# A change to a kernel

A Trainium2 kernel in raw Bass. Each change is traced through the code before it is run; then its result is given, and at the end why.

## The inputs

From the reference program:

~~~python
kernel_name = 'mk_hybrid_d1_jaxref_r8_f5af06'
~~~

The reference program's inputs, by name, type and shape:

~~~text
L0_attn_a_x: float32 [8, 512, 128]
L0_attn_a_norm_w: float32 [128]
L0_attn_a_Wq: float32 [128, 128]
L0_attn_a_Wk: float32 [128, 128]
L0_attn_a_Wv: float32 [128, 128]
L0_attn_a_Wqf: float32 [8, 16]
L0_attn_a_Wkf: float32 [8, 16]
L0_attn_a_Wout: float32 [256, 128]
L0_attn_b_xk: float32 [4, 128, 128]
L0_attn_b_xv: float32 [4, 128, 128]
L0_attn_b_time_decay: float32 [128, 1]
L0_attn_b_time_first: float32 [128, 1]
L0_attn_b_time_mix_k: float32 [1, 1, 128]
L0_attn_b_time_mix_v: float32 [1, 1, 128]
L0_attn_b_time_mix_r: float32 [1, 1, 128]
L0_attn_b_Wk: float32 [128, 128]
L0_attn_b_Wv: float32 [128, 128]
L0_attn_b_Wr: float32 [128, 128]
L0_attn_b_Wo: float32 [128, 128]
L0_ffn_router_w: float32 [128, 8]
L0_ffn_router_b: float32 [8]
L0_ffn_w1: float32 [8, 128, 1024]
L0_ffn_w2: float32 [8, 512, 128]
~~~

## The kernel

This version passes the check below. Parts that the changes do not touch are left out, as marked.

~~~python
import concourse.bass as bass
from concourse import mybir
from contextlib import ExitStack
F32 = mybir.dt.float32
BF16 = mybir.dt.bfloat16
I32 = mybir.dt.int32
U32 = mybir.dt.uint32
ALU = mybir.AluOpType
ACT = mybir.ActivationFunctionType
AX = mybir.AxisListType
P = 128
B = 8
T = 512
TPB = T // P
NT = B * TPB
H = 16
HD = P // H
FEAT = 16
WIN = 64
NW = T // WIN
NP = H // 2
PARTS = 3
ROWS = 6 * HD
BIAS = 2 * ROWS
SROWS = BIAS + 2 * PARTS
NEG = -1.0e30
# ... lines 27 to 32 stand in the diff
EPS_LIN = 1e-6
EPS_RWKV = 1e-8
K_CLAMP = 60.0
PRODUCTS = [(0, 0), (0, 1), (0, 2), (1, 0), (1, 1), (2, 0)]
class Chain:
    def __init__(self, engine, sem):
        self.engine, self.sem, self.base, self.n = engine, sem, 0, 0
    def at(self, base):
        self.base, self.n = base, 0
    def link(self, ins):
        self.n += 1
        ins.then_inc(self.sem, 1)
        self.engine.wait_ge(self.sem, self.base + self.n)
def layernorm_stats(nc, ch, x, stats, mv):
# ... lines 47 to 49 left out
    for t in range(NT):
        last = nc.vector.bn_aggr(mv[:, t, :], stats[:, t, :])
    return last
def build(nc, x_in, norm_w, Wq, Wk, Wv, Wqf, Wkf, Wout, xk_in, xv_in, time_decay, time_first,
          mix_k, mix_v, mix_r, Wk_b, Wv_b, Wr_b, Wo_b, router_w, router_b, w1, w2, out):
    x_tiles = x_in.rearrange("b (t p) d -> p (b t) d", p=P)
    out_tiles = out.rearrange("b (t p) d -> p (b t) d", p=P)
# ... lines 57 to 64 stand in the diff
        X = sb("X", [P, NT, P])
        ident = sb("ident", [P, P])
        identb = sb("identb", [P, P], BF16)
        mv = sb("mv", [P, NT, 2])
        rstd = sb("rstd", [P, NT])
        stats = sb("stats", [P, NT, 6])
        half = sb("half", [P, NT])
        slot_idx = sb("slot_idx", [P, NT], U32)
        expert = sb("expert", [1, SLOTS], I32)
        pmax = sb("pmax", [P, NT])
        build_prep(nc, x_tiles, norm_w, Wq, Wk, Wv, Wqf, Wkf, X, ident, identb, mv, rstd, stats, half,
                   parts_dram, v_dram)
# ... lines 77 to 96 stand in the diff
    NL = 4 * len(LIN)
    NU = NL + 4
    LOADS = 6 * len(PRODUCTS) + 1
    with ExitStack() as ctx:
        def sb(name, shape, dt=F32):
            return ctx.enter_context(nc.sbuf_tensor(name, shape, dt))
        def sem(name):
            return ctx.enter_context(nc.semaphore(name))
        def both(name):
            return [sem(name + "_even"), sem(name + "_odd")]
        sc = ctx.enter_context(nc.psum_tensor("scores", [P, 2, 1024], F32))
        acc = ctx.enter_context(nc.psum_tensor("acc", [P, 2, 2, T], F32))
# ... lines 109 to 122 left out
        loaded, nm_stored, nm_loaded = both("loaded"), both("negmax_stored"), both("negmax_loaded")
        vpad_s = both("vpad_ready")
        zero_s, const_s, pch, vch = sem("zeroed"), sem("consts"), sem("pool_steps"), sem("dve_steps")
        masked_s = sem("lin_masked")
        sp_go, pool_go, pe_go = sem("sp_goes"), sem("pool_goes"), sem("pe_goes")
        mjob, tjob, ujob = sem("max_scores"), sem("max_transposed"), sem("scores_ready")
        maxed, split_s, exped, pv_s = sem("max_done"), sem("negmax_ready"), sem("weights_ready"), sem("unit_summed")
        norm_s = (sem("lin_normalised"), sem("win_normalised"))
        block = ctx.enter_context(nc.Block())
        @block.sync
        def _(sp):
            sp.wait_ge(zero_s, 1)
            with sp.Fori(0, B // 2) as i:
                for u in range(2):
                    b = i * 2 + u
                    sp.wait_ge(pv_s, b * NU)
                    sp.sem_inc(sp_go, 1)
                    sp.wait_ge(vpad_s[u], i * 4)
                    sp.sem_inc(sp_go, 1)
                    for hh in range(2):
                        for c, (kp, qp) in enumerate(PRODUCTS):
                            lo = hh * ROWS + c * HD
                            for dst, which, part in ((qs[u][lo:lo + HD, hh, :, :], 0, qp),
                                                     (ks[u][lo:lo + HD, :, WIN:], 1, kp),
                                                     (k2s[u][lo:lo + HD, :, :], 2, kp)):
                                sp.dma_start(dst, parts_dram[which, bass.ds(b, 1), part, 64 * hh:64 * hh + 64, :]
                                             .rearrange("b (h d) t -> (b d) h t", d=HD)).then_inc(loaded[u], 16)
                    sp.dma_start(v[u][:], v_dram[bass.ds(b, 1)].rearrange("b p w n -> p (b w) n")).then_inc(loaded[u], 16)
        @block.gpsimd
        def _(pool):
# ... lines 153 to 157 left out
            pool.sem_inc(zero_s, 1)
# ... lines 159 to 177 left out
            with pool.Fori(0, B // 2) as i:
                for u in range(2):
                    pool.wait_ge(loaded[u], i * (16 * LOADS) + 16 * LOADS)
# ... lines 181 to 249 left out
        def _(pe):
            pe.wait_ge(const_s, 5)
            pe.sem_inc(pv_s, NU)
            def lin_scores(u, j, slot, a):
                p = j + 4 * a
                for kc, col in LIN[slot]:
                    for hh in range(2):
                        at = T * hh + col
                        mm = nc.tensor.matmul(sc[:, a, at:at + T - P * kc], k2s[u][:, p, P * kc:P * kc + P],
                                              qs[u][0:BIAS, hh, p, P * kc:], start=True, stop=True)
                return mm
            def win_scores(u, j, a):
                p = j + 4 * a
                for f in range(2):
# ... lines 264 to 266 left out
                    for w in range(4 * f, 4 * f + 4):
                        mm = nc.tensor.matmul(sc[:, a, P * w:P * w + P], ks[u][:, p, WIN * w:WIN * w + P],
# ... lines 269 to 271 left out
            def sums(u, n):
# ... lines 273 to 279 left out
                for x, (w, col, width, at) in enumerate(todo):
                    for which in range(2):
                        for a in range(2):
                            for hh in range(2):
                                g = a + 2 * hh
                                lhsT = ones[:, j, :] if which else vpad[u][:, w, g, j, :]
                                mm = nc.tensor.matmul(acc[32 * g:32 * g + 32, k, which, col:col + width], lhsT,
# ... lines 287 to 290 left out
            with pe.Fori(0, B // 2) as i:
                for u in range(2):
                    b = i * 2 + u
                    pe.wait_ge(loaded[u], i * (16 * LOADS) + 16 * LOADS)
                    pe.wait_ge(exped, i * (4 * NU) + 2 * u * NU)
                    for m in range(NP):
                        if m >= 2:
                            pe.wait_ge(maxed, i * (2 * NP) + u * NP + m - 1)
                        for f in range(2):
# ... lines 300 to 302 left out
                            for w in range(4 * f, 4 * f + 4):
                                for hh in range(2):
                                    mm = nc.tensor.matmul(sc[WIN * hh:WIN * hh + WIN, m % 2, P * w:P * w + P],
# ... lines 306 to 308 left out
                        mm.then_inc(mjob, 1)
                    pe.wait_ge(maxed, i * (2 * NP) + u * NP + NP)
                    pe.sem_inc(pe_go, 1)
                    nc.tensor.transpose(sc[0:NP * NW, 1, 0:P], mx[:, u, :, :].rearrange("p m w -> p (m w)"), ident[:])\
                        .then_inc(tjob, 1)
                    for n in range(NU + 1):
# ... lines 315 to 326 left out
                        if n >= 1:
# ... lines 328 to 334 left out
                                pe.wait_ge(masked_s, i * (4 * NL) + 2 * u * NL + 2 * m + 2)
                            else:
                                pe.wait_ge(exped, i * (4 * NU) + 2 * u * NU + 2 * m + 2)
                            mm = sums(u, m)
                            mm.then_inc(pv_s, 1)
# ... lines 340 to 357 stand in the diff
            for b in range(B):
                if b >= 2:
                    pe.wait_ge(add_s, b - 1)
                for t in range(TPB):
                    for k in range(2):
                        mm = nc.tensor.matmul(ps[:, b % 2, P * t:P * t + P], Y[:, b, k, P * t:P * t + P], wo[:, k, :],
                                              start=k == 0, stop=k == 1)
# ... lines 365 to 371 stand in the diff
                nc.vector.tensor_tensor(x, ps[:, b % 2, :], x, ALU.add).then_inc(add_s, 1)
def norm_scale(nc, pool, ch, mv, rstd, half):
    ch.link(nc.gpsimd.tensor_scalar(rstd[:], mv[:, :, 1], EPS_LN, None, ALU.add))
    return nc.gpsimd.tensor_tensor(rstd[:], rstd[:], half[:], ALU.pow)
def build_route(nc, name, X, xn, ident, mv, rstd, stats, half, router_w, router_b, slot_idx, expert, pmax,
                xs_dram, weights):
    with ExitStack() as ctx:
        def sb(n, shape, dt=F32):
            return ctx.enter_context(nc.sbuf_tensor(f"{name}_{n}", shape, dt))
        def sem(n):
            return ctx.enter_context(nc.semaphore(f"{name}_{n}"))
        trp = ctx.enter_context(nc.psum_tensor(f"{name}_trp", [P, 2, T], F32))
        logit_ps = ctx.enter_context(nc.psum_tensor(f"{name}_logit_ps", [P, NT, E], F32))
        cnt_ps = ctx.enter_context(nc.psum_tensor(f"{name}_cnt_ps", [P, 2, 512], F32))
        xT = sb("xT", [P, 2, T])
# ... lines 387 to 392 left out
        before, oneb = sb("before", [P, P], BF16), sb("oneb", [P, P], BF16)
        ones = sb("ones", [P, E * NT])
        tot, cum, place = (sb(n, [P, E, NT]) for n in ("tot", "cum", "place"))
        count, tiles, end, off = (sb(n, [P, E]) for n in ("count", "tiles", "end", "off"))
        steps = sb("steps", [P, NT])
        slotno = sb("slotno", [1, SLOTS])
        ended, past = sb("ended", [1, SLOTS, E]), sb("past", [1, SLOTS])
        slotf = sb("slotf", [P, NT])
# ... lines 401 to 406 stand in the diff
        block = ctx.enter_context(nc.Block())
        @block.sync
        def _(sp):
            sp.dma_start(rw[:], router_w).then_inc(r_in, 16)
            sp.dma_start(rb[:], router_b.partition_broadcast(P)).then_inc(r_in, 16)
# ... lines 412 to 418 stand in the diff
        def _(pool):
            ch = Chain(pool, pch)
            ch.link(nc.gpsimd.memset(before[:], 1.0))
            nc.gpsimd.affine_select(out=before[:], in_=before[:], compare_op=ALU.is_gt, fill=0.0, base=0,
                                    pattern=[[1, P]], channel_multiplier=-1).then_inc(const_s, 1)
            nc.gpsimd.memset(oneb[:], 1.0).then_inc(const_s, 1)
            nc.gpsimd.memset(ones[:], 1.0).then_inc(const_s, 1)
            nc.gpsimd.iota(weight[:], [[-1, E]], base=E, channel_multiplier=0,
                           allow_small_or_imprecise_dtypes=True).then_inc(const_s, 1)
            nc.gpsimd.iota(steps[:], [[P, NT]], base=0, channel_multiplier=0,
                           allow_small_or_imprecise_dtypes=True).then_inc(const_s, 1)
            ch.link(nc.gpsimd.iota(slotno[:], [[1, SLOTS]], base=0, channel_multiplier=0,
# ... lines 431 to 436 stand in the diff
                                             in_=xn[:, t, :], in_offset=None).then_inc(sorted_s, 16)
            pool.wait_ge(sorted_s, 16 * NT)
        @block.scalar
        def _(act):
            for b in range(B):
                act.wait_ge(tr_s, b + 1)
                if b >= 2:
                    act.wait_ge(logit_s, b - 1)
                nc.scalar.activation(xT[:, b % 2, :], trp[:, b % 2, :], ACT.Copy).then_inc(xT_s, 1)
            act.wait_ge(shift_s, 1)
            nc.scalar.activation(ex[:], ex[:], ACT.Exp).then_inc(exp_s, 1)
        @block.tensor
        def _(pe):
            pe.wait_ge(r_in, 32)
            for b in range(B + 1):
                if b < B:
                    pe.wait_ge(xn_s, b + 1)
# ... lines 454 to 460 stand in the diff
                    for t in range(TPB):
                        mm = nc.tensor.matmul(logit_ps[:, TPB * (b - 1) + t, :], xT[:, (b - 1) % 2, P * t:P * t + P],
                                              rw[:], start=True, stop=True)
                    mm.then_inc(logit_s, 1)
            pe.wait_ge(hot_s, 1)
            pe.wait_ge(const_s, 2)
            h = hotb[:].rearrange("p e t -> p (e t)")
            nc.tensor.matmul(cnt_ps[:, 0, 0:E * NT], before[:], h, start=True, stop=True).then_inc(cnt_s, 1)
            nc.tensor.matmul(cnt_ps[:, 1, 0:E * NT], oneb[:], h, start=True, stop=True).then_inc(cnt_s, 1)
        @block.vector
        def _(dve):
            V = nc.vector
            ch = Chain(dve, vch)
            layernorm_stats(nc, ch, X, stats, mv).then_inc(stat_s, 1)
# ... lines 475 to 481 stand in the diff
            dve.wait_ge(const_s, 5)
            wide = [P, NT, E]
            ch.link(V.tensor_tensor(logit[:], logit_ps[:], rb[:].unsqueeze(1).broadcast_to(wide), ALU.add))
            ch.link(V.tensor_reduce(best[:], logit[:], AX.X, ALU.max))
            top = best[:].unsqueeze(2).broadcast_to(wide)
            V.tensor_tensor(ex[:], logit[:], top, ALU.subtract).then_inc(shift_s, 1)
            ch.link(V.tensor_tensor(eq[:], logit[:], top, ALU.is_equal))
            ch.link(V.tensor_tensor(cand[:], eq[:], weight[:].unsqueeze(1).broadcast_to(wide), ALU.mult))
            ch.link(V.tensor_reduce(total[:], cand[:], AX.X, ALU.max))
            ch.link(V.tensor_tensor(hot[:].rearrange("p e t -> p t e"), cand[:], total[:].unsqueeze(2).broadcast_to(wide),
                                    ALU.is_equal))
            V.tensor_copy(hotb[:], hot[:]).then_inc(hot_s, 1)
# ... lines 494 to 499 stand in the diff
                                         tot[:].rearrange("p e t -> p (e t)"), 0.0, ALU.mult, ALU.add))
            ch.link(V.tensor_reduce(count[:], tot[:], AX.X, ALU.add))
            ch.link(V.tensor_tensor(place[:], count[:].unsqueeze(2).broadcast_to([P, E, NT]),
                                    steps[:].unsqueeze(1).broadcast_to([P, E, NT]), ALU.is_gt))
            ch.link(V.tensor_reduce(tiles[:], place[:], AX.X, ALU.add))
# ... lines 505 to 514 left out
            ch.link(V.tensor_reduce(slotf[:], place[:].rearrange("p e t -> p t e"), AX.X, ALU.add))
            V.tensor_copy(slot_idx[:], slotf[:]).then_inc(slot_s, 1)
            dve.wait_ge(pch, 2)
            ch.link(V.tensor_tensor(ended[:], slotno[:].unsqueeze(2).broadcast_to([1, SLOTS, E]),
                                    end[0:1, :].unsqueeze(1).broadcast_to([1, SLOTS, E]), ALU.is_ge))
# ... lines 520 to 636 stand in the diff
        def sb(n, shape, dt=F32):
            return ctx.enter_context(nc.sbuf_tensor(f"rwkv_{n}", shape, dt))
        def sem(n):
            return ctx.enter_context(nc.semaphore(f"rwkv_{n}"))
        ps = ctx.enter_context(nc.psum_tensor("rwkv_ps", [P, 2, 3, T], F32))
        ops = ctx.enter_context(nc.psum_tensor("rwkv_out", [P, 2, T], F32))
# ... lines 643 to 649 left out
        xT = sb("xT", [P, B, 1 + T])
# ... lines 651 to 653 left out
        w_in, tr_s, wT_s, w_s, stat_s, scale_s, xn_s, xtr_s, xT_s = (sem(n) for n in (
            "loaded", "w_transposed", "wT_ready", "w_ready", "stats_done", "scales_done", "xn_ready", "x_transposed",
            "xT_ready"))
        k_s, v_s, r_s, kmin_s, kc_s, er_s, o_s, out_s, add_s, pch, vch, ach, lam_s = (sem(n) for n in (
            "k_psum", "v_psum", "r_psum", "k_clamped", "k_exp", "r_exp", "o_ready", "out_psum", "added", "pool_steps",
            "dve_steps", "act_steps", "lam_ready"))
        block = ctx.enter_context(nc.Block())
        @block.sync
        def _(sp):
            for k, w in enumerate((Wk_b, Wv_b, Wr_b, Wo_b)):
                sp.dma_start(wraw[:, k, :], w).then_inc(w_in, 16)
            for k, m in enumerate((mix_k, mix_v, mix_r)):
                sp.dma_start(mix[:, k:k + 1], m.rearrange("a b c -> c (a b)")).then_inc(w_in, 16)
            sp.dma_start(td[:], time_decay).then_inc(w_in, 16)
            sp.dma_start(tf[:], time_first).then_inc(w_in, 16)
        @block.gpsimd
        def _(pool):
            ch = Chain(pool, pch)
            pool.wait_ge(stat_s, 1)
            norm_scale(nc, pool, ch, mv, rstd, half).then_inc(scale_s, 1)
        @block.scalar
        def _(act):
            ch = Chain(act, ach)
            act.wait_ge(w_in, 16 * 9)
            ch.link(nc.scalar.activation(etd[:], td[:], ACT.Exp))
            nc.scalar.activation(etf[:], tf[:], ACT.Exp).then_inc(lam_s, 1)
            nc.scalar.activation(lam[:], etd[:], ACT.Exp, scale=-1.0).then_inc(lam_s, 1)
            for b in range(B):
                act.wait_ge(xtr_s, b + 1)
                nc.scalar.activation(xT[:, b, 1:], ops[:, b % 2, :], ACT.Copy).then_inc(xT_s, 1)
            with act.Fori(0, B // 2) as i:
                for u in range(2):
                    b = i * 2 + u
                    act.wait_ge(kmin_s, b + 1)
                    act.wait_ge(o_s, i * 2)
                    nc.scalar.activation(kc[:, u, :], kmin[:, u, :], ACT.Exp).then_inc(kc_s, 1)
                    act.wait_ge(r_s, b + 1)
                    nc.scalar.activation(er[:, u, :], ps[:, u, 2, :], ACT.Exp, scale=-1.0).then_inc(er_s, 1)
        @block.tensor
        def _(pe):
            pe.wait_ge(w_in, 16 * 9)
            for k in range(4):
                tr = nc.tensor.transpose(ps[:, 0, 0, P * k:P * k + P], wraw[:, k, :], ident[:])
            tr.then_inc(tr_s, 1)
            for b in range(B):
                pe.wait_ge(xn_s, b + 1)
# ... lines 700 to 706 stand in the diff
            with pe.Fori(0, B // 2) as i:
                for u in range(2):
                    b = i * 2 + u
                    pe.wait_ge(o_s, i * 2)
# ... lines 711 to 716 left out
                    pe.wait_ge(add_s, i * 2)
                    for t in range(TPB):
                        mm = nc.tensor.matmul(ops[:, u, P * t:P * t + P], o[:, u, P * t:P * t + P], wT[:, 3, :],
                                              start=True, stop=True)
                    mm.then_inc(out_s, 1)
        @block.vector
        def _(dve):
            V = nc.vector
            ch = Chain(dve, vch)
            V.memset(xT[:, :, 0], 0.0)
            V.memset(sk[:, :, 0], 0.0)
            V.memset(sv[:, :, 0], 0.0)
            V.memset(onew[:], 1.0)
            layernorm_stats(nc, ch, X, stats, mv).then_inc(stat_s, 1)
# ... lines 731 to 737 stand in the diff
            dve.wait_ge(tr_s, 1)
            ch.link(V.tensor_copy(wT[:].rearrange("p k n -> p (k n)"), ps[:, 0, 0, :]))
            for k in range(3):
                V.tensor_scalar(wcur[:, k, :], wT[:, k, :], mix[:, k:k + 1], None, ALU.mult)
                w = V.tensor_scalar(wold[:, k, :], wT[:, k, :], old[:, k:k + 1], None, ALU.mult)
# ... lines 743 to 745 left out
            first = ch.n
            per = 8
            with dve.Fori(0, B // 2) as i:
                ch.at(i * (2 * per) + first)
                for u in range(2):
# ... lines 751 to 765 left out
                    dve.wait_ge(out_s, i * 2)
                    V.tensor_tensor(o[:, u, :], num[:], rd[:], ALU.mult).then_inc(o_s, 1)
                    dve.wait_ge(out_s, b + 1)
                    x = X[:, bass.ds(b * TPB, TPB), :].rearrange("p t d -> p (t d)")
                    V.tensor_tensor(x, ops[:, u, :], x, ALU.add).then_inc(add_s, 1)
                    assert ch.n - n0 == per
def build_prep(nc, x_tiles, norm_w, Wq, Wk, Wv, Wqf, Wkf, X, ident, identb, mv, rstd, stats, half,
               parts_dram, v_dram):
    with ExitStack() as ctx:
        def sb(name, shape, dt=F32):
            return ctx.enter_context(nc.sbuf_tensor(name, shape, dt))
        def sem(name):
            return ctx.enter_context(nc.semaphore(name))
        ps = ctx.enter_context(nc.psum_tensor("prep_ps", [P, 8, 512], F32))
# ... lines 780 to 795 left out
        x_in_s, w_in_s = sem("x_loaded"), sem("w_loaded")
        const_s, pch, vch = sem("consts"), sem("pool_steps"), sem("dve_steps")
        stat_s, scale_s = sem("stats_done"), sem("scales_done")
        feat_ps, feat_s = sem("feat_psum"), sem("feat_done")
        hn_s, hnT_s, hT_s = sem("hn_ready"), sem("hnT_psum"), sem("hT_ready")
        q_s, k_s, kT_s, k2_s, v_s = (sem("q_psum"), sem("k_psum"), sem("kT_ready"), sem("k2_psum"),
                                     sem("v_psum"))
        part1_s, split_s, vs_s = sem("first_part"), sem("split_done"), sem("v_ready")
        stored = [sem("stored_even"), sem("stored_odd")]
        block = ctx.enter_context(nc.Block())
        @block.sync
        def _(sp):
            for q in range(4):
                sp.dma_start(X[:, 8 * q:8 * q + 8, :], x_tiles[:, 8 * q:8 * q + 8, :]).then_inc(x_in_s, 16)
            for dst, src in ((wq, Wq), (wk, Wk), (wv, Wv)):
                sp.dma_start(dst[:], src).then_inc(w_in_s, 16)
            sp.dma_start(nw[:], norm_w.rearrange("(p a) -> p a", a=1)).then_inc(w_in_s, 16)
            with nc.allow_non_contiguous_dma("128 numbers"):
                sp.dma_start(wqfT[:], Wqf.rearrange("d f -> f d")).then_inc(w_in_s, 16)
                sp.dma_start(wkfT[:], Wkf.rearrange("d f -> f d")).then_inc(w_in_s, 16)
            with sp.Fori(0, B // 2) as i:
                for u in range(2):
                    b = i * 2 + u
                    sp.wait_ge(split_s, i * 6 + 3 * u + 3)
                    for n in range(3):
                        sp.dma_start(parts_dram[n, bass.ds(b, 1)].rearrange("b c p t -> p (b c) t"), parts[:, u, n])\
                            .then_inc(stored[u], 16)
                    sp.wait_ge(vs_s, i * 4 + 2 * u + 2)
                    sp.dma_start(v_dram[bass.ds(b, 1)].rearrange("b p w n -> p (b w) n"), vs[:, u]).then_inc(stored[u], 16)
            for u in range(2):
                sp.wait_ge(stored[u], 16 * 4 * B // 2)
        @block.gpsimd
        def _(pool):
# ... lines 829 to 833 left out
            nc.gpsimd.affine_select(out=ident[:], in_=ident[:], compare_op=ALU.not_equal, fill=1.0,
                                    base=0, pattern=[[-1, P]], channel_multiplier=1)
# ... lines 836 to 854 left out
        def _(act):
            with act.Fori(0, B // 2) as i:
                for u in range(2):
                    act.wait_ge(hnT_s, i * 2 + u + 1)
                    nc.scalar.activation(hT[:, u, WIN:], ps[:, 0, :], ACT.Copy).then_inc(hT_s, 1)
                    act.wait_ge(k_s, i * 2 + u + 1)
                    nc.scalar.activation(kT[:, u, :], ps[:, 2, :], ACT.Copy).then_inc(kT_s, 1)
                    act.wait_ge(stored[u], i * (16 * 4))
                    act.wait_ge(q_s, i * 2 + u + 1)
                    nc.scalar.activation(parts[:, u, 0, 0, :], ps[:, 1, :], ACT.Copy).then_inc(part1_s, 1)
                    nc.scalar.activation(parts[:, u, 1, 0, :], ps[:, 2, :], ACT.Copy).then_inc(part1_s, 1)
                    act.wait_ge(k2_s, i * 2 + u + 1)
                    nc.scalar.activation(parts[:, u, 2, 0, :], ps[:, 3, :], ACT.Copy).then_inc(part1_s, 1)
                    for q in range(2):
                        act.wait_ge(v_s, i * 4 + 2 * u + q + 1)
                        nc.scalar.activation(vs[:, u, 4 * q:4 * q + 4, :], ps[:, 4 + q, :], ACT.Copy).then_inc(vs_s, 1)
# ... lines 871 to 931 left out
def kernel(**inputs):
# ... lines 933 to 938 left out
    for name in _INS:
        a = _np.ascontiguousarray(inputs[name])
        arrays[f"in_{name}_dram"] = a
        args.append(nc.dram_tensor(f"in_{name}_dram", a.shape, _mybir.dt.from_np(a.dtype), kind="ExternalInput").ap())
# ... lines 943 to 946 left out
~~~

## The check

Each version is built for the chip and then run in the instruction-level simulator with its race detector on. The run must end, and the outputs must be finite and agree with the reference within bounds. A version can fail by a data race, a semaphore race, a deadlock, NaN or inf, wrong values, a read of memory that it has not written, or a refusal by the build. The simulator fills memory that was never written with NaN and refuses most reads of bytes that still belong to an earlier tile.

## Change 1, to the kernel above

~~~diff
--- before.py
+++ after.py
@@ -27,6 +27,7 @@
 E = 8
 FFN = 512
 KF = FFN // P
+ROW = P + 4
 SLOTS = NT + E - 1
 EPS_LN = 1e-5
 EPS_RMS = 1e-6
@@ -57,8 +58,8 @@
     parts_dram = nc.dram_tensor("parts_dram", (3, B, PARTS, P, T), BF16).ap()
     v_dram = nc.dram_tensor("v_dram", (B, P, NW, P), F32).ap()
     negmax_dram = nc.dram_tensor("negmax_dram", (B, 2, PARTS, NP * NW, WIN), BF16).ap()
-    xs_dram = nc.dram_tensor("xs_dram", (SLOTS * P, P), F32).ap()
-    ys_dram = nc.dram_tensor("ys_dram", (SLOTS * P, P), F32).ap()
+    xs_dram = {name: nc.dram_tensor(f"{name}_xs_dram", (SLOTS * P, ROW), F32).ap() for name in ("ffn1", "ffn2")}
+    y_dram = nc.dram_tensor("y_dram", ((NT + SLOTS) * P, P), F32).ap()
     with ExitStack() as ctx:
         def sb(name, shape, dt=F32):
             return ctx.enter_context(nc.sbuf_tensor(name, shape, dt))
@@ -77,20 +78,21 @@
         with nc.sbuf_tensor("Y", [P, B, 2, T], F32) as Y:
             build_attention(nc, ident, identb, Y, parts_dram, v_dram, negmax_dram)
             build_outproj(nc, X, Y, Wout, xs_dram)
-        w1s = sb("w1s", [P, E, 2 * FFN])
+        w1s = sb("w1s", [P, E, 2, FFN])
         w2s = sb("w2s", [P, E, KF, P])
-        xn = sb("xn", [P, NT, P])
+        xn = sb("xn", [P, NT, ROW])
+        yg = sb("yg", [P, NT, P])
         first = (w1, w2, w1s, w2s)
         for name in ("ffn1", "ffn2"):
             build_route(nc, name, X, xn, ident, mv, rstd, stats, half, router_w, router_b, slot_idx, expert, pmax,
-                        xs_dram, first)
-            build_experts(nc, name, ident, w1s, w2s, expert, xs_dram, ys_dram)
+                        xs_dram[name], first)
+            build_experts(nc, name, ident, w1s, w2s, expert, xs_dram[name], y_dram)
             if name == "ffn1":
-                build_combine(nc, name, X, xn, slot_idx, pmax, ys_dram, None)
+                build_combine(nc, name, X, yg, y_dram, None)
                 build_rwkv(nc, X, xn, ident, mv, rstd, stats, half, time_decay, time_first, mix_k, mix_v, mix_r,
                            Wk_b, Wv_b, Wr_b, Wo_b)
             else:
-                build_combine(nc, name, X, xn, slot_idx, pmax, ys_dram, out_tiles)
+                build_combine(nc, name, X, yg, y_dram, out_tiles)
             first = None
 def build_attention(nc, ident, identb, Y, parts_dram, v_dram, negmax_dram):
     LIN = [[(0, 0)], [(1, 0)], [(2, 0), (3, 2 * P)]]
@@ -340,18 +342,24 @@
 def build_outproj(nc, X, Y, Wout, xs_dram):
     with ExitStack() as ctx:
         wo = ctx.enter_context(nc.sbuf_tensor("wo", [P, 2, P], F32))
-        zero = ctx.enter_context(nc.sbuf_tensor("zero", [P, P], F32))
+        empty = ctx.enter_context(nc.sbuf_tensor("empty", [P, SLOTS, ROW], F32))
         ps = ctx.enter_context(nc.psum_tensor("out_ps", [P, 2, T], F32))
-        w_in, zero_s, cleared, out_s, add_s = (ctx.enter_context(nc.semaphore(n)) for n in (
-            "wout_loaded", "zero_tile", "slots_cleared", "out_psum", "out_added"))
+        w_in, memset_s, zero_s, cleared, out_s, add_s = (ctx.enter_context(nc.semaphore(n)) for n in (
+            "wout_loaded", "empty_zeroed", "empty_tile", "slots_cleared", "out_psum", "out_added"))
         block = ctx.enter_context(nc.Block())
+        @block.gpsimd
+        def _(pool):
+            nc.gpsimd.memset(empty[:], 0.0).then_inc(memset_s, 1)
+            pool.wait_ge(memset_s, 1)
+            nc.gpsimd.iota(empty[:, :, P].bitcast(U32), [[P, SLOTS]], base=NT * P, channel_multiplier=1).then_inc(zero_s, 1)
         @block.sync
         def _(sp):
             sp.dma_start(wo[:], Wout.rearrange("(k p) n -> p k n", k=2)).then_inc(w_in, 16)
             sp.wait_ge(zero_s, 1)
-            sp.dma_start(xs_dram.rearrange("(s p) d -> p s d", p=P),
-                         zero[:].unsqueeze(1).broadcast_to([P, SLOTS, P])).then_inc(cleared, 16)
-            sp.wait_ge(cleared, 16)
+            for xs in xs_dram.values():
+                sp.dma_start(xs.rearrange("(s p) d -> p s d", p=P),
+                             empty[:]).then_inc(cleared, 16)
+            sp.wait_ge(cleared, 32)
         @block.tensor
         def _(pe):
             pe.wait_ge(w_in, 16)
@@ -365,7 +373,6 @@
                 mm.then_inc(out_s, 1)
         @block.vector
         def _(dve):
-            nc.vector.memset(zero[:], 0.0).then_inc(zero_s, 1)
             for b in range(B):
                 dve.wait_ge(out_s, b + 1)
                 x = X[:, TPB * b:TPB * b + TPB, :].rearrange("p t d -> p (t d)")
@@ -401,6 +408,7 @@
         r_in, w_in, stat_s, scale_s, xn_s, tr_s, xT_s, logit_s = (sem(n) for n in (
             "router_loaded", "weights_loaded", "stats_done", "scales_done", "xn_ready", "xn_transposed", "xT_ready",
             "logits_ready"))
+        fill_s = sem("rows_filled")
         const_s, pch, vch, shift_s, exp_s, hot_s, cnt_s, slot_s, sorted_s = (sem(n) for n in (
             "consts", "pool_steps", "dve_steps", "logits_shifted", "exp_done", "hot_ready", "counts_ready",
             "slots_ready", "sorted"))
@@ -412,7 +420,7 @@
             if weights:
                 w1, w2, w1s, w2s = weights
                 for e in range(E):
-                    sp.dma_start(w1s[:, e, :], w1[e]).then_inc(w_in, 16)
+                    sp.dma_start(w1s[:, e, :, :].rearrange("p a n -> p (a n)"), w1[e]).then_inc(w_in, 16)
                     sp.dma_start(w2s[:, e, :, :], w2[e].rearrange("(k p) n -> p k n", p=P)).then_inc(w_in, 16)
                 sp.wait_ge(w_in, 32 * E)
         @block.gpsimd
@@ -431,6 +439,9 @@
                                    allow_small_or_imprecise_dtypes=True))
             pool.wait_ge(stat_s, 1)
             norm_scale(nc, pool, ch, mv, rstd, half).then_inc(scale_s, 1)
+            nc.gpsimd.iota(xn[:, :, P].bitcast(U32), [[P, NT]], base=0, channel_multiplier=1).then_inc(fill_s, 1)
+            nc.gpsimd.memset(xn[:, :, P + 2:], 0.0).then_inc(fill_s, 1)
+            pool.wait_ge(fill_s, 2)
             pool.wait_ge(slot_s, 1)
             for t in range(NT):
                 nc.gpsimd.indirect_dma_start(out=xs_dram, out_offset=bass.IndirectOffsetOnAxis(ap=slot_idx[:, t:t + 1], axis=0),
@@ -454,7 +465,7 @@
                     if b >= 2:
                         pe.wait_ge(xT_s, b - 1)
                     for t in range(TPB):
-                        tr = nc.tensor.transpose(trp[:, b % 2, P * t:P * t + P], xn[:, TPB * b + t, :], ident[:])
+                        tr = nc.tensor.transpose(trp[:, b % 2, P * t:P * t + P], xn[:, TPB * b + t, 0:P], ident[:])
                     tr.then_inc(tr_s, 1)
                 if b:
                     pe.wait_ge(xT_s, b)
@@ -475,7 +486,7 @@
             dve.wait_ge(scale_s, 1)
             for b in range(B):
                 for t in range(TPB * b, TPB * b + TPB):
-                    k = V.tensor_scalar(xn[:, t, :], X[:, t, :], mv[:, t, 0:1], rstd[:, t:t + 1], ALU.subtract, ALU.mult)
+                    k = V.tensor_scalar(xn[:, t, 0:P], X[:, t, :], mv[:, t, 0:1], rstd[:, t:t + 1], ALU.subtract, ALU.mult)
                 k.then_inc(xn_s, 1)
             dve.wait_ge(logit_s, B)
             dve.wait_ge(r_in, 32)
@@ -494,6 +505,7 @@
             dve.wait_ge(exp_s, 1)
             ch.link(V.tensor_reduce(total[:], ex[:], AX.X, ALU.add))
             ch.link(V.reciprocal(pmax[:], total[:]))
+            ch.link(V.tensor_copy(xn[:, :, P + 1], pmax[:]))
             dve.wait_ge(cnt_s, 2)
             ch.link(V.tensor_copy(tot[:].rearrange("p e t -> p (e t)"), cnt_ps[:, 1, 0:E * NT]))
             ch.link(V.tensor_tensor_scan(cum[:].rearrange("p e t -> p (e t)"), ones[:],
@@ -520,117 +532,166 @@
             ch.link(V.tensor_reduce(past[:], ended[:], AX.X, ALU.add))
             ch.link(V.tensor_scalar(past[:], past[:], float(E - 1), None, ALU.min))
             ch.link(V.tensor_copy(expert[:], past[:]))
-def build_experts(nc, name, ident, w1s, w2s, expert, xs_dram, ys_dram):
-    R = 3
+def build_experts(nc, name, ident, w1s, w2s, expert, xs_dram, y_dram):
+    R = 4
     with ExitStack() as ctx:
         def sb(n, shape, dt=F32):
             return ctx.enter_context(nc.sbuf_tensor(f"{name}_{n}", shape, dt))
+        sems = []
         def sem(n):
-            return ctx.enter_context(nc.semaphore(f"{name}_{n}"))
-        up = ctx.enter_context(nc.psum_tensor(f"{name}_up", [P, R, 2, FFN], F32))
+            sems.append(nc.alloc_semaphore(f"{name}_{n}"))
+            return sems[-1]
+        ctx.callback(nc.clear_and_free_semaphores, sems)
+        up = ctx.enter_context(nc.psum_tensor(f"{name}_up", [P, 2, 2, FFN], F32))
         hid_ps = ctx.enter_context(nc.psum_tensor(f"{name}_hid_ps", [P, KF, P], F32))
-        xT_ps = ctx.enter_context(nc.psum_tensor(f"{name}_xT_ps", [P, P], F32))
-        xt, xT = sb("xt", [P, R, P]), sb("xTs", [P, R, P])
+        xT_ps = ctx.enter_context(nc.psum_tensor(f"{name}_xT_ps", [P, 512], F32))
+        y_ps = ctx.enter_context(nc.psum_tensor(f"{name}_y_ps", [P, 2, 512], F32))
+        xt, xT = sb("xt", [P, R, ROW]), sb("xTs", [P, R, P])
         sa, hg, hgT, yo = sb("sa", [P, R, FFN]), sb("hg", [P, R, FFN]), sb("hgT", [P, R, KF, P]), sb("yo", [P, R, P])
         loaded = [sem(f"tile_loaded{u}") for u in range(R)]
         stored = [sem(f"tile_stored{u}") for u in range(R)]
-        tr_s, xT_s, a_s, g_s, silu_s, hg_s, hgtr_s, hgT_s, y_s, yo_s, pe_go = (sem(n) for n in (
+        tr_s, xT_s, a_s, g_s, silu_s, hg_s, hgtr_s, hgT_s, y_s, yo_s, pe_go, pool_go = (sem(n) for n in (
             "x_transposed", "xT_ready", "a_psum", "g_psum", "silu_done", "hidden_ready", "hidden_transposed",
-            "hiddenT_ready", "y_psum", "y_ready", "pe_goes"))
+            "hiddenT_ready", "y_psum", "y_ready", "pe_goes", "pool_goes"))
         block = ctx.enter_context(nc.Block())
         xs_v = xs_dram.rearrange("(s p) d -> s p d", p=P)
-        ys_v = ys_dram.rearrange("(s p) d -> s p d", p=P)
+        def steps(engine, step):
+            for i in (0, 1):
+                for u in range(R):
+                    step(i, u)
+            with engine.Fori(2, (SLOTS + 1) // R - 1) as i:
+                for u in range(R):
+                    step(i, u)
+            for u in range(R):
+                step((SLOTS + 1) // R - 1, u)
+        def has(s, lo, hi=SLOTS):
+            return not isinstance(s, int) or lo <= s < hi
         @block.sync
         def _(sp):
-            with sp.Fori(0, SLOTS // R) as i:
-                for u in range(R):
-                    s = i * R + u
-                    sp.wait_ge(tr_s, i * R)
+            def load(i, u):
+                s = i * R + u
+                if has(s, 0):
+                    if has(s, R):
+                        sp.wait_ge(stored[u], i * 16)
                     sp.dma_start(xt[:, u, :], xs_v[bass.ds(s, 1)].rearrange("a p d -> p (a d)")).then_inc(loaded[u], 16)
+            steps(sp, load)
+        @block.gpsimd
+        def _(pool):
+            def store(i, u):
+                s = i * R + u
+                if has(s, 0):
+                    pool.wait_ge(yo_s, s + 1)
+                    pool.sem_inc(pool_go, 1)
+                    nc.gpsimd.indirect_dma_start(
+                        out=y_dram, out_offset=bass.IndirectOffsetOnAxis(ap=xt[:, u, P:P + 1].bitcast(U32), axis=0),
+                        in_=yo[:, u, :], in_offset=None).then_inc(stored[u], 16)
+            steps(pool, store)
+            for u in range(R):
+                pool.wait_ge(stored[u], 16 * ((SLOTS - 1 - u) // R + 1))
         @block.scalar
         def _(act):
-            with act.Fori(0, SLOTS // R) as i:
-                for u in range(R):
-                    s = i * R + u
+            def step(i, u):
+                s, v = i * R + u, (u - 1) % R
+                if has(s, 0):
                     act.wait_ge(a_s, s + 1)
-                    act.wait_ge(hg_s, i * R)
-                    nc.scalar.activation(sa[:, u, :], up[:, u, 0, :], ACT.Silu).then_inc(silu_s, 1)
-                    act.wait_ge(hgtr_s, s + 1)
-                    act.wait_ge(y_s, i * R)
-                    nc.scalar.activation(hgT[:, u], hid_ps[:], ACT.Copy).then_inc(hgT_s, 1)
-                    act.wait_ge(yo_s, s + 1)
-                    act.dma_start(ys_v[bass.ds(s, 1)].rearrange("a p d -> p (a d)"), yo[:, u, :]).then_inc(stored[u], 16)
-            for u in range(R):
-                act.wait_ge(stored[u], 16 * SLOTS // R)
+                    if has(s, R):
+                        act.wait_ge(hg_s, s - R + 1)
+                    nc.scalar.activation(sa[:, u, :], up[:, u % 2, 0, :], ACT.Silu).then_inc(silu_s, 1)
+                if has(s, 1, SLOTS + 1):
+                    act.wait_ge(hgtr_s, s)
+                    if has(s, R + 1, SLOTS + 1):
+                        act.wait_ge(y_s, s - R)
+                    nc.scalar.activation(hgT[:, v], hid_ps[:], ACT.Copy).then_inc(hgT_s, 1)
+            steps(act, step)
         @block.vector
         def _(dve):
-            with dve.Fori(0, SLOTS // R) as i:
-                for u in range(R):
-                    s = i * R + u
-                    dve.wait_ge(tr_s, s + 1)
-                    dve.wait_ge(g_s, i * R)
-                    nc.vector.tensor_copy(xT[:, u, :], xT_ps[:]).then_inc(xT_s, 1)
+            def step(i, u):
+                s, v, n = i * R + u, (u - 1) % R, (u + 1) % R
+                if has(s, 0):
+                    dve.wait_ge(g_s, s + 1)
                     dve.wait_ge(silu_s, s + 1)
-                    dve.wait_ge(g_s, s + 1)
-                    dve.wait_ge(hgtr_s, i * R)
-                    nc.vector.tensor_tensor(hg[:, u, :], up[:, u, 1, :], sa[:, u, :], ALU.mult).then_inc(hg_s, 1)
-                    dve.wait_ge(y_s, s + 1)
-                    dve.wait_ge(stored[u], i * 16)
-                    nc.vector.tensor_copy(yo[:, u, :], up[:, u, 0, 0:P]).then_inc(yo_s, 1)
+                    if has(s, R):
+                        dve.wait_ge(hgtr_s, s - R + 1)
+                    nc.vector.tensor_tensor(hg[:, u, :], up[:, u % 2, 1, :], sa[:, u, :], ALU.mult).then_inc(hg_s, 1)
+                if has(s, 0, SLOTS - 1):
+                    dve.wait_ge(tr_s, s + 2)
+                    if has(s, R - 1, SLOTS - 1):
+                        dve.wait_ge(g_s, s - R + 2)
+                    nc.vector.tensor_copy(xT[:, n, :], xT_ps[:, 0:P]).then_inc(xT_s, 1)
+                if has(s, 1, SLOTS + 1):
+                    dve.wait_ge(y_s, s)
+                    if has(s, R + 1, SLOTS + 1):
+                        dve.wait_ge(stored[v], (i - 1) * 16 if u == 0 else i * 16)
+                    nc.vector.tensor_scalar(yo[:, v, :], y_ps[:, v % 2, 0:P], xt[:, v, P + 1:P + 2], None, ALU.mult)\
+                        .then_inc(yo_s, 1)
+            dve.wait_ge(tr_s, 1)
+            nc.vector.tensor_copy(xT[:, 0, :], xT_ps[:, 0:P]).then_inc(xT_s, 1)
+            steps(dve, step)
         @block.tensor
         def _(pe):
-            with pe.Fori(0, SLOTS // R) as i:
-                for u in range(R):
-                    s = i * R + u
-                    e = pe.value_load(expert[0:1, bass.ds(s, 1)], min_val=0, max_val=E - 1)
-                    pe.wait_ge(xT_s, s)
-                    pe.wait_ge(loaded[u], i * 16 + 16)
-                    pe.sem_inc(pe_go, 1)
-                    nc.tensor.transpose(xT_ps[:], xt[:, u, :], ident[:]).then_inc(tr_s, 1)
+            def transpose_x(u):
+                return nc.tensor.transpose(xT_ps[:, 0:P], xt[:, u, 0:P], ident[:])
+            def weights(w, s, lo):
+                e = pe.value_load(expert[0:1, bass.ds(s, 1)], min_val=0, max_val=E - 1)
+                return [w[:, bass.ds(e, 1)].rearrange("p a k n -> p (a k) n")[:, k, :] for k in lo]
+            def step(i, u):
+                s, v, n = i * R + u, (u - 1) % R, (u + 1) % R
+                if has(s, 0):
+                    wa, wg = weights(w1s, s, (0, 1))
                     pe.wait_ge(xT_s, s + 1)
-                    pe.wait_ge(yo_s, i * R)
-                    pe.sem_inc(pe_go, 1)
-                    nc.tensor.matmul(up[:, u, 0, :], xT[:, u, :], w1s[:, bass.ds(e, 1), 0:FFN].rearrange("p a n -> p (a n)"),
-                                     start=True, stop=True).then_inc(a_s, 1)
-                    nc.tensor.matmul(up[:, u, 1, :], xT[:, u, :], w1s[:, bass.ds(e, 1), FFN:].rearrange("p a n -> p (a n)"),
-                                     start=True, stop=True).then_inc(g_s, 1)
-                    pe.wait_ge(hg_s, s + 1)
-                    pe.wait_ge(hgT_s, s)
+                    if has(s, 2):
+                        pe.wait_ge(hg_s, s - 1)
+                        pe.sem_inc(pe_go, 1)
+                    nc.tensor.matmul(up[:, u % 2, 0, :], xT[:, u, :], wa, start=True, stop=True).then_inc(a_s, 1)
+                if has(s, 1, SLOTS + 1):
+                    pe.wait_ge(hg_s, s)
+                    if has(s, 2, SLOTS + 1):
+                        pe.wait_ge(hgT_s, s - 1)
                     pe.sem_inc(pe_go, 1)
                     for k in range(KF):
-                        tr = nc.tensor.transpose(hid_ps[:, k, :], hg[:, u, P * k:P * k + P], ident[:])
+                        tr = nc.tensor.transpose(hid_ps[:, k, :], hg[:, v, P * k:P * k + P], ident[:])
                     tr.then_inc(hgtr_s, 1)
-                    pe.wait_ge(hgT_s, s + 1)
+                if has(s, 0):
+                    nc.tensor.matmul(up[:, u % 2, 1, :], xT[:, u, :], wg, start=True, stop=True).then_inc(g_s, 1)
+                if has(s, 0, SLOTS - 1):
+                    pe.wait_ge(loaded[n], (i + (u == R - 1)) * 16 + 16)
+                    pe.wait_ge(xT_s, s + 1)
+                    pe.sem_inc(pe_go, 1)
+                    transpose_x(n).then_inc(tr_s, 1)
+                if has(s, 1, SLOTS + 1):
+                    wd = weights(w2s, s - 1, range(KF))
+                    pe.wait_ge(hgT_s, s)
+                    if has(s, 3, SLOTS + 1):
+                        pe.wait_ge(yo_s, s - 2)
                     pe.sem_inc(pe_go, 1)
                     for k in range(KF):
-                        mm = nc.tensor.matmul(up[:, u, 0, 0:P], hgT[:, u, k, :],
-                                              w2s[:, bass.ds(e, 1), k, :].rearrange("p a n -> p (a n)"),
-                                              start=k == 0, stop=k == KF - 1)
+                        mm = nc.tensor.matmul(y_ps[:, v % 2, 0:P], hgT[:, v, k, :], wd[k], start=k == 0, stop=k == KF - 1)
                     mm.then_inc(y_s, 1)
-def build_combine(nc, name, X, yg, slot_idx, pmax, ys_dram, out_tiles):
+            pe.wait_ge(loaded[0], 16)
+            transpose_x(0).then_inc(tr_s, 1)
+            steps(pe, step)
+def build_combine(nc, name, X, yg, y_dram, out_tiles):
+    Q = 8
     with ExitStack() as ctx:
-        got, add_s, out_s = (ctx.enter_context(nc.semaphore(f"{name}_{n}")) for n in ("gathered", "added", "out_stored"))
+        got = [ctx.enter_context(nc.semaphore(f"{name}_gathered{q}")) for q in range(NT // Q)]
+        add_s, out_s = (ctx.enter_context(nc.semaphore(f"{name}_{n}")) for n in ("added", "out_stored"))
         block = ctx.enter_context(nc.Block())
-        @block.gpsimd
-        def _(pool):
-            for t in range(NT):
-                nc.gpsimd.indirect_dma_start(out=yg[:, t, :], out_offset=None, in_=ys_dram,
-                                             in_offset=bass.IndirectOffsetOnAxis(ap=slot_idx[:, t:t + 1], axis=0))\
-                    .then_inc(got, 16)
+        @block.sync
+        def _(sp):
+            for q in range(NT // Q):
+                sp.dma_start(yg[:, Q * q:Q * q + Q, :],
+                             y_dram[Q * P * q:Q * P * (q + 1), :].rearrange("(t p) d -> p t d", p=P)).then_inc(got[q], 16)
+            if out_tiles is not None:
+                for q in range(NT // Q):
+                    sp.wait_ge(add_s, q + 1)
+                    sp.dma_start(out_tiles[:, Q * q:Q * q + Q, :], X[:, Q * q:Q * q + Q, :]).then_inc(out_s, 16)
+                sp.wait_ge(out_s, 16 * (NT // Q))
         @block.vector
         def _(dve):
-            dve.wait_ge(got, 16 * NT)
-            for t in range(NT):
-                k = nc.vector.scalar_tensor_tensor(X[:, t, :], yg[:, t, :], pmax[:, t:t + 1], X[:, t, :], ALU.mult, ALU.add)
-                if t % 8 == 7:
-                    k.then_inc(add_s, 1)
-        @block.sync
-        def _(sp):
-            if out_tiles is not None:
-                for q in range(NT // 8):
-                    sp.wait_ge(add_s, q + 1)
-                    sp.dma_start(out_tiles[:, 8 * q:8 * q + 8, :], X[:, 8 * q:8 * q + 8, :]).then_inc(out_s, 16)
-                sp.wait_ge(out_s, 16 * (NT // 8))
+            for q in range(NT // Q):
+                dve.wait_ge(got[q], 16)
+                x = X[:, Q * q:Q * q + Q, :]
+                nc.vector.tensor_tensor(x, x, yg[:, Q * q:Q * q + Q, :], ALU.add).then_inc(add_s, 1)
 def build_rwkv(nc, X, xn, ident, mv, rstd, stats, half, time_decay, time_first, mix_k, mix_v, mix_r,
                Wk_b, Wv_b, Wr_b, Wo_b):
     with ExitStack() as ctx:
@@ -700,7 +761,7 @@
                 if b >= 2:
                     pe.wait_ge(xT_s, b - 1)
                 for t in range(TPB):
-                    tr = nc.tensor.transpose(ops[:, b % 2, P * t:P * t + P], xn[:, TPB * b + t, :], ident[:])
+                    tr = nc.tensor.transpose(ops[:, b % 2, P * t:P * t + P], xn[:, TPB * b + t, 0:P], ident[:])
                 tr.then_inc(xtr_s, 1)
             pe.wait_ge(w_s, 1)
             pe.wait_ge(xT_s, B)
@@ -731,7 +792,7 @@
             dve.wait_ge(scale_s, 1)
             for b in range(B):
                 for t in range(TPB * b, TPB * b + TPB):
-                    k = V.tensor_scalar(xn[:, t, :], X[:, t, :], mv[:, t, 0:1], rstd[:, t:t + 1], ALU.subtract, ALU.mult)
+                    k = V.tensor_scalar(xn[:, t, 0:P], X[:, t, :], mv[:, t, 0:1], rstd[:, t:t + 1], ALU.subtract, ALU.mult)
                 k.then_inc(xn_s, 1)
             dve.wait_ge(w_in, 16 * 9)
             ch.link(V.tensor_scalar(old[:], mix[:], -1.0, 1.0, ALU.mult, ALU.add))
~~~

### Trace

1. The hunks, in order.
   - Constants: `ROW = P + 4` = 132, with SLOTS = 39.
   - `build`: two `xs_dram` tensors of (4992, 132), `y_dram` of (71·128, 128), `w1s` reshaped to four dimensions, `xn` widened, new `yg`, changed calls.
   - `build_outproj`: `zero` becomes `empty` [P,39,132], filled by gpsimd; `memset_s`, `zero_s`, `cleared` to 32.
   - `build_route`: `fill_s`; columns P to P+3 of `xn`; the transpose and normalise use `0:P`; one added `ch.link`.
   - `build_experts`: R = 4, a skewed pipeline, new PSUM layout, a scatter on gpsimd, semaphores allocated by list.
   - `build_combine`: plain loads into `yg`, one semaphore per quarter, one add.
   - `build_rwkv`: `xn[..., 0:P]`.

2. Row indices. Tokens get `iota(xn[:, :, P].bitcast(U32), [[P, NT]], base=0, channel_multiplier=1)`, so 128t + p, 0 to 4095. Empty slot rows get base NT·P = 4096 plus 128s + p, 4096 to 9087. `y_dram` has 71·128 = 9088 rows, so the last index fits. Each token sits in one slot and overwrites one prefilled row, so scatter indices are unique within a DMA. The combine reads `"(t p) d -> p t d"`, which is row 128t + p. Consistent.

3. Does stale content survive from ffn1 into ffn2? `for xs in xs_dram.values()` clears both tensors, so each route scatters into a freshly prefilled one. Rows 0 to 4095 of `y_dram` are all rewritten by ffn2. Closed by the separate tensors.

4. Who writes each byte of `xn` and `empty`? `xn`: 0:P by DVE, P by iota, P+1 by `tensor_copy(xn[:, :, P + 1], pmax[:])`, P+2: by memset. The scatter waits `fill_s` ≥ 2 and `slot_s` ≥ 1; the copy is a linked step before `slot_s`. In `empty`, memset and iota overlap; `pool.wait_ge(memset_s, 1)` stands between. The index bits read as fp32 are tiny finite numbers, and the PE transposes take only `0:P`. The extra link moves no hard-coded count: `wait_ge(pch, 2)` concerns the gpsimd chain, which gains no link.

5. Space. PSUM in experts: `up` 4 banks, `hid_ps` 1, `xT_ps` 1, `y_ps` 2; 8 in all, exactly the eight banks the Trainium skill's PSUM page gives. SBUF persistent growth is 512 B in `xn` and 16384 B in `yg`; the rwkv locals are partly left out, so no total can be formed, but the visible tensors leave wide room. Expert locals are 2112 + 2048 + 3·8192 + 2048 = 30784 B.

6. Trip counts. (39+1)//4 = 10. `steps` runs i = 0, 1, then Fori 2 to 8, then i = 9. Static s is 0..7 and 36..39; the loop covers 8..35, where every `has` condition with lower bound at most 5 and upper bound at least 38 is true. At s = 39 only the `has(s, 1, SLOTS + 1)` parts run; at s = 38 `has(s, 0, SLOTS - 1)` is false, so no tile 39 is transposed or copied. PE and DVE agree on this.

7. First trips. PE transposes tile 0, tr_s = 1; DVE copies, xT_s = 1. PE s=0: a_s = 1, g_s = 1, transpose tile 1, tr_s = 2. ACT silu_s = 1; DVE hg_s = 1, then tr_s ≥ 2 and xT_s = 2. PE s=1: waits xT_s ≥ 2, a_s = 2; hg_s ≥ 1, hgtr_s = 1; g_s = 2; tile 2 transposed; waits hgT_s ≥ 1, which ACT gives after silu tile 1; y_s = 1. DVE s=1 then reaches y_s ≥ 1 after xT_s = 3. No engine waits on something behind itself.

8. Middle trip s = 10, i=2, u=2. Is each buffer free on reuse?
   - `up[0]` was used by tile 8: `hg_s ≥ 9` means DVE finished tile 8, and that multiply itself waited for `silu_s`, so both banks are free.
   - `hid_ps` for tile 9: hgT_s ≥ 9 means tile 8 was copied.
   - `xT_ps` for tile 11: xT_s ≥ 11 means tile 10 was copied.
   - `y_ps[1]` for tile 9 follows tile 7: yo_s ≥ 8.
   - `hgT[1]` follows tile 5: y_s ≥ 6. `sa[2]` follows tile 6: hg_s ≥ 7. `hg[2]`: hgtr_s ≥ 7. `xT[3]` follows tile 7: g_s ≥ 8, and its a matmul is earlier on PE; the Trainium skill's TensorE page says matmuls complete in program order.
   
   All close. Since R is even, parity of u equals parity of s, and no bank is shared by a writer and an unfinished reader.

9. DMA rings. Tile 11's load waits `stored[3] ≥ 32`, i.e. tiles 3 and 7 stored. The store follows yo of its tile, which follows the PE reads and DVE's read of column P+1, and its completion covers its index read from `xt`. So the overwrite is safe. For `yo[v]` at u = 0, s = 12, tile 11 waits (3−1)·16 = 32, two stores of ring 3; correct. Each loaded and stored semaphore has one DMA in flight, which meets the DMA page's warning about shared semaphores. PE's load for n at u = 3 asks (i+1)·16+16; correct.

10. Can the ring cycle? PE step s needs loaded tile s+1, hence stored tile s−3, whose yo is in DVE step s−2, needing nothing from PE later than y in PE step s−2. No cycle. Final gpsimd waits: u=0,1,2 give 10 stores, u=3 gives 9; 39 in total.

11. Operand legality. `tensor_scalar` takes one PSUM tensor and an SBUF [P,1] scalar. GpSimd touches no PSUM. The matmul weights are `(a k) n` slices at one runtime e; bounds hold. Runs of waits are no longer than three before DVE work, and the PE groups keep a `sem_inc`.

12. Do the semaphore clears race? `ctx.callback` is registered before the Block, so it runs after the Block exits. Whether that builder call orders its clear against the next block is not in the printed lines. Likewise `value_load` now occurs 30 times per call of `build_experts`, against 3; the register pool's handling is unseen. Both remain residual risks, not findings.

13. Combine. `got[q]` separates quarters; the add reads `X` and `yg`, writes X in place, and the store waits `add_s ≥ q + 1`. The scatter's completion was waited by gpsimd before the experts block ended. The gate pmax is applied once, in `yo`, and no longer in the combine; the value is unchanged.

14. Weighing: no fault found in indices, counts, banks or order. The riskiest access is the SP reload of `xt[:, u]` under the scatter that reads its index from it; `sp.wait_ge(stored[u], i * 16)` closes it. What remains is build-side behaviour of register use and semaphore clearing. The forecast is a pass.

Verdict before the run: it passes the check (chance of passing: 79 in 100).

### Result

The version failed with a semaphore race.

~~~text
SemaphoreRace: SP (I-5777) increments semaphore 171:ffn1_gathered0 from 0 to 16 but is not ordered after Pool (I-5773), which cleared it: on hardware the increment may land before that and be discarded.
~~~

## Trying a fix

Step 12 left this open as a risk. Pool instruction I-5773 cleared semaphore 171, and SP instruction I-5777 raises it from 0 to 16 as `ffn1_gathered0`. The change makes `sem` in `build_experts` use `nc.alloc_semaphore` and registers `ctx.callback(nc.clear_and_free_semaphores, sems)`. After the block that call clears on Pool and frees the numbers. `build_combine` likely gets 171 from them, and its first SP instruction is the `yg` load, with no wait before it. The old combine began with gathers on Pool itself. The repair must order the clear before every engine's next use. `nc.semaphore` contexts serve the other builders, and in some of them SP also starts with an unwaited DMA, as in `build_route`. Restoring that form mends both calls; a wait in combine would cover only one user.

~~~diff
--- before.py
+++ after.py
@@ -538,9 +538,6 @@
         def sb(n, shape, dt=F32):
             return ctx.enter_context(nc.sbuf_tensor(f"{name}_{n}", shape, dt))
-        sems = []
         def sem(n):
-            sems.append(nc.alloc_semaphore(f"{name}_{n}"))
-            return sems[-1]
-        ctx.callback(nc.clear_and_free_semaphores, sems)
+            return ctx.enter_context(nc.semaphore(f"{name}_{n}"))
         up = ctx.enter_context(nc.psum_tensor(f"{name}_up", [P, 2, 2, FFN], F32))
         hid_ps = ctx.enter_context(nc.psum_tensor(f"{name}_hid_ps", [P, KF, P], F32))
~~~

Each semaphore of `build_experts` is again released by the context form that precedes unwaited SP loads elsewhere, so the combine's increments should follow the clears. The count is unchanged: 8 ring semaphores and 12 others. No wait, tile or bank moves. The release inside `nc.semaphore` is not printed, and the race may have hidden a fault in the later combine, the rwkv part or ffn2; both risks are modest. Chance of passing: 88 in 100.

The patched version stopped with an error in the simulator.

~~~text
RuntimeError: Attempt to update semaphore #121 ffn2_pool_goes but uncleared and last updated by stored_odd
~~~

### A second try, on top of the first

The race no longer shows, but the first patch fell short: `nc.semaphore` hands a number back without clearing it. The simulator stopped at #121, now `ffn2_pool_goes`, last updated by `stored_odd`. That is the last of 22 names in `build_prep`, so its first is likely 100, leaving 156 numbers. Printed names up to `ffn2_pool_goes`, taken last of 20 in ffn2's `build_experts`, are 22 + 25 + 6 + 18 + 20 + 6 + 22 + 18 + 20 = 157, one too many; the last combine needs 6 more. So the other builders were safe through unused numbers, and the change's clearing was needed. Its missing part is an order after the Pool clear. The repair restores it and adds an uncleared semaphore that Pool raises afterwards and the other four engines await.

~~~diff
--- before.py
+++ after.py
@@ -538,6 +538,20 @@
         def sb(n, shape, dt=F32):
             return ctx.enter_context(nc.sbuf_tensor(f"{name}_{n}", shape, dt))
+        clear_s = ctx.enter_context(nc.semaphore(f"{name}_sems_cleared"))
+        sems = []
         def sem(n):
-            return ctx.enter_context(nc.semaphore(f"{name}_{n}"))
+            sems.append(nc.alloc_semaphore(f"{name}_{n}"))
+            return sems[-1]
+        def clear_sems():
+            nc.clear_and_free_semaphores(sems)
+            with nc.Block() as fence:
+                @fence.gpsimd
+                def _(pool):
+                    pool.sem_inc(clear_s, 1)
+                def cleared(engine):
+                    engine.wait_ge(clear_s, 1)
+                for on in (fence.sync, fence.scalar, fence.vector, fence.tensor):
+                    on(cleared)
+        ctx.callback(clear_sems)
         up = ctx.enter_context(nc.psum_tensor(f"{name}_up", [P, 2, 2, FFN], F32))
         hid_ps = ctx.enter_context(nc.psum_tensor(f"{name}_hid_ps", [P, KF, P], F32))
~~~

Pool clears, then raises `clear_s`; SP, ACT, DVE and PE pass only after that, so any reuse of 171 and its fellows follows the clear. `clear_s` is a separate, unused number, so no stale value can release a wait. The demand is at most 163 - 40 + 2 = 125 names plus 20 cleared ones, under 156. Risks are the extra block opened in the callback and a fault in the ffn2 tail that neither run reached. Chance of passing: 84 in 100.

The patched version passed the check.

The run confirms the handshake after the clear, though the patched version was not run on a chip. It cures the fault and keeps the clearing. It gives up any overlap between the clear and later work of four engines. The first try's "Restoring that form mends both calls" was false: the second run stopped in ffn2. So was its "the combine's increments should follow the clears": that form hands a number back with no clear to follow. The 156 numbers, and "safe through unused numbers", rest on an allocation order not printed, and the counts of names take in printed lines only.

## Why change 1 failed

The rule is the message's: a later increment must be ordered after the clear of its semaphore. The Trainium skill's DMA page also wants a DMA semaphore to be 0 at first use.

The second run adds the other half: a number left raised and handed back without a clear may not be updated under a new name. Before the change no clear stood here, and likely no number had to serve twice, so there was nothing for SP's first load to overtake. Reuse of a number left raised needs the clear and also an order after it.

A chip is exposed too: the Trainium skill's overview says engines run in parallel and synchronise only through semaphores. A lost increment could leave `dve.wait_ge(got[q], 16)` waiting for ever (not run).

The trace in hindsight. Step 12 reached the right line, asked whether the clear is ordered "against the next block", and then filed it under "residual risks, not findings". It did not look at the other side. Step 13 read `got[q]` only for its quarters, and did not ask what precedes the first increment. Step 14 then called the clearing "build-side behaviour" and named the SP reload of `xt[:, u]` the riskiest access; the fault was an order at run time.

The printed code showed an explicit clear registered before the Block, with no barrier or wait beside it, and SP opening the next block with an increment on a newly allocated semaphore. The clearing engine is not printed, but only a clear by SP itself, or an order that is not printed (inside the call or between the two blocks), could have ordered the pair.

That the old `nc.semaphore` form worked was no proof that it clears. Counting the semaphores could raise the question of reuse, but the size of the free pool and its order are not printed. The patched version keeps the clear and adds the order.

Step 11's "the PE groups keep a `sem_inc`" is also too broad: the `wg` matmul, the `wa` matmul of tiles 0 and 1 and the opening `transpose_x(0)` have none. That did not cause this failure. The ring arithmetic of steps 6 to 10 recounts correctly.

To carry over. When a change replaces scoped semaphores with an explicit clear-and-free, find the first increment, on any engine and in any later block, of an id that may be reused, and look for a barrier, a wait or the order of one engine's queue that puts it after the clear. Before going back to the scoped form, ask whether it clears at all and whether the ids last.
